# A change to a kernel

A Trainium2 kernel in Tile. Each change is traced through the code before it is run; then its result is given, and at the end why.

## The inputs

From the reference program:

~~~python
kernel_name = 'mk_decoder_preln_d4_seqx_r8_5da453'
~~~

The reference program's inputs, by name, type and shape:

~~~text
x: float32 [32, 128, 128]
ctx_1024: float32 [32, 128, 128]
mask_BxS2_ik0: int32 [32, 128]
mask_BxSxS2_fk0: float32 [32, 128, 128]
L0_attn_in_proj_w: float32 [800, 128]
L0_attn_conv_w: float32 [512, 4]
L0_attn_conv_b: float32 [512]
L0_attn_dt_bias: float32 [32]
L0_attn_A_log: float32 [32]
L0_attn_D_skip: float32 [32]
L0_attn_norm_w: float32 [256]
L0_attn_out_proj_w: float32 [128, 256]
L0_attn_ln_w: float32 [128]
L0_attn_ln_b: float32 [128]
L0_xattn_Wq1: float32 [128, 512]
L0_xattn_Wk1: float32 [128, 512]
L0_xattn_Wv1: float32 [128, 512]
L0_xattn_Wk2: float32 [128, 512]
L0_xattn_Wv2: float32 [128, 512]
L0_xattn_Wo: float32 [512, 128]
L0_xattn_bo: float32 [128]
L0_ffn_gate_w: float32 [16, 128]
L0_ffn_gate_bias: float32 [16]
L0_ffn_Wg: float32 [16, 64, 128]
L0_ffn_Wu: float32 [16, 64, 128]
L0_ffn_Wd: float32 [16, 128, 64]
L0_ffn_Ws_g: float32 [128, 128]
L0_ffn_Ws_u: float32 [128, 128]
L0_ffn_Ws_d: float32 [128, 128]
L1_attn_Wc_down: float32 [128, 64]
L1_attn_Wq_up: float32 [64, 128]
L1_attn_Wkv_up: float32 [64, 16]
L1_attn_Wc_proj: float32 [128, 128]
L1_xattn_Wq: float32 [128, 128]
L1_xattn_bq: float32 [128]
L1_xattn_Wk: float32 [128, 128]
L1_xattn_bk: float32 [128]
L1_xattn_Wv: float32 [128, 128]
L1_xattn_bv: float32 [128]
L1_xattn_Wo: float32 [128, 128]
L1_xattn_bo: float32 [128]
L1_ffn_rw1: float32 [128, 128]
L1_ffn_rb1: float32 [128]
L1_ffn_rw2: float32 [128, 8]
L1_ffn_rb2: float32 [8]
L1_ffn_ew1: float32 [8, 128, 256]
L1_ffn_eb1: float32 [8, 256]
L1_ffn_ew2: float32 [8, 256, 128]
L1_ffn_eb2: float32 [8, 128]
L2_attn_wq: float32 [128, 128]
L2_attn_bq: float32 [128]
L2_attn_wk: float32 [128, 128]
L2_attn_bk: float32 [128]
L2_attn_wv: float32 [128, 128]
L2_attn_bv: float32 [128]
L2_xattn_wq: float32 [128, 128]
L2_xattn_wk: float32 [128, 128]
L2_xattn_wv: float32 [128, 128]
L2_xattn_fc_w: float32 [128, 128]
L2_xattn_fc_b: float32 [128]
L2_xattn_rel_table: float32 [511, 16]
L2_ffn_Wr: float32 [128, 8]
L2_ffn_Wu: float32 [7, 128, 512]
L2_ffn_Wg: float32 [7, 128, 512]
L2_ffn_Wd: float32 [7, 512, 128]
L2_ffn_Wu_s: float32 [128, 512]
L2_ffn_Wg_s: float32 [128, 512]
L2_ffn_Wd_s: float32 [512, 128]
L3_attn_key_param: float32 [1, 32, 128]
L3_attn_Wq: float32 [128, 128]
L3_attn_bq: float32 [128]
L3_attn_Wk: float32 [128, 128]
L3_attn_bk: float32 [128]
L3_attn_Wv: float32 [128, 128]
L3_attn_bv: float32 [128]
L3_attn_Wo: float32 [128, 128]
L3_attn_bo: float32 [128]
L3_xattn_Wout: float32 [128, 128]
L3_xattn_bout: float32 [128]
L3_ffn_weight_q: int8 [128, 128]
L3_ffn_weight_scale: float32 [128]
L3_ffn_bias: float32 [128]
~~~

## The kernel

This version passes the check below. Parts that the changes do not touch are left out, as marked.

~~~python
from contextlib import ExitStack
import numpy as np
import concourse.bacc as bacc
import concourse.bass as bass
import concourse.tile as tile
from concourse import mybir
from concourse.bass_utils import run_bass_kernel_spmd
F32 = mybir.dt.float32
BF16 = mybir.dt.bfloat16
I32 = mybir.dt.int32
I8 = mybir.dt.int8
AF = mybir.ActivationFunctionType
# ... lines 13 to 15 left out
B, S, D = 32, 128, 128
VALS = 6
CBLS = 4
HALF = B * S // 2
G = 8
J = 4
UNIT = 1536
EPS = 1e-5
# ... lines 24 to 26 left out
        self.at, self.parts, self.n = {}, [], 0
# ... lines 28 to 30 left out
        self.at[name] = (a.shape[0], self.n, a.shape[1])
        self.parts.append(a)
        self.n += a.shape[1]
    def array(self, rows=128):
# ... lines 35 to 38 left out
    def view(self, t, name, rows=None):
        r, c, n = self.at[name]
        return t[0 : rows or r, c : c + n]
def constants():
# ... lines 43 to 62 left out
    c.add("nhalf", np.full((128, 4), -0.5))
# ... lines 64 to 72 left out
def layout(i):
    first, small, rows, wide = Columns(), Columns(), Columns(), Columns()
    w = i["L0_attn_in_proj_w"].T
    first.add("zd", np.concatenate([w[:, :256], w[:, 768:]], 1))
    first.add("xbc", w[:, 256:768])
    first.add("out", split(i["L0_attn_out_proj_w"].T))
# ... lines 79 to 81 left out
    first.add("D", split(np.repeat(i["L0_attn_D_skip"], 8)[:, None]))
# ... lines 83 to 95 left out
    for name in ("L2_attn_bv", "L3_attn_bv"):
        rows.add(name, i[name][None])
# ... lines 98 to 104 left out
    for name in ("Wq", "Wk", "Wv", "Wo"):
        w = i["L1_xattn_" + name].T
        small.add("x1_" + name, w)
        small.add("a3_" + name, i["L3_attn_" + name])
    for name in ("wq", "wk", "wv"):
        small.add("a2_" + name, i["L2_attn_" + name].T)
        w = i["L2_xattn_" + name].T
        small.add("x2_" + name, w)
    small.add("x2_fc", i["L2_xattn_fc_w"].T)
    small.add("f2_Wr", i["L2_ffn_Wr"])
    small.add("a3_kp", i["L3_attn_key_param"][0].T)
    small.add("x3_W", i["L3_xattn_Wout"].T)
# ... lines 117 to 123 left out
    small.add("f0_gate", i["L0_ffn_gate_w"].T)
    small.add("f0_sg", i["L0_ffn_Ws_g"].T)
    small.add("f0_su", i["L0_ffn_Ws_u"].T)
    small.add("f0_sd", i["L0_ffn_Ws_d"].T)
# ... lines 128 to 136 left out
    up = i["L1_ffn_ew1"].transpose(1, 0, 2).reshape(128, 2048)
    down = split(i["L1_ffn_ew2"].reshape(2048, 128))
    unit(up[:, :1024])
    unit(up[:, 1024:], down[:, :512])
    unit(down[:, 512:])
    shared = (i["L2_ffn_Wu_s"], i["L2_ffn_Wg_s"], split(i["L2_ffn_Wd_s"]))
    unit(*shared)
    experts = [(i["L2_ffn_Wu"][e], i["L2_ffn_Wg"][e], split(i["L2_ffn_Wd"][e])) for e in range(7)] + [shared]
    experts = np.concatenate([np.concatenate(parts, 1) for parts in experts], 0)
    return first, small, wide, rows, np.concatenate(units, 1), experts
class Ordered:
# ... lines 148 to 151 left out
    def __getattr__(self, name):
        f = getattr(self.engine, name)
        def call(*args, **kwargs):
            d = f(*args, **kwargs)
            if self.kept:
                if self.last is not None:
                    info = mybir.DependencyInfo(mybir.DependencyClass.NoSync, mybir.DependencyReason.DATA)
                    self.tc.add_manual_dep(d.ins, self.last.name, info, reason="the order of the program")
                self.last = d.ins
            return d
        return call
def program(ctx, tc, cols, x, ctxt, mask, drop, dfirst, dsmall, dwide, drows, dunits, dexperts, dconst, drel, dwq, out):
    nc = tc.nc
    V, A, T = (Ordered(tc, engine) for engine in (nc.vector, nc.scalar, nc.tensor))
    P, SY = nc.gpsimd, nc.sync
    cfirst, csmall, cwide, crows, cconst = cols
    const = ctx.enter_context(tc.tile_pool(name="const", bufs=1))
    units = ctx.enter_context(tc.tile_pool(name="units", bufs=4))
    big = ctx.enter_context(tc.tile_pool(name="big", bufs=1))
    mid = ctx.enter_context(tc.tile_pool(name="mid", bufs=1))
    sm = ctx.enter_context(tc.tile_pool(name="sm", bufs=4))
    dram = ctx.enter_context(tc.tile_pool(name="dram", bufs=1, space=bass.MemoryType.DRAM))
    pp = ctx.enter_context(tc.tile_pool(name="pp", bufs=2, space=PSUM))
    def ps(shape=(128, 512), dtype=F32):
        return pp.tile(list(shape), dtype, tag="ps", name="ps", bufs=2)
    def two(shape=(128, 2, 512)):
        return pp.tile(list(shape), F32, tag="two", name="two", bufs=2)
# ... lines 179 to 184 left out
    def gmid(shape=(128, 512), dtype=F32):
        return mid.tile(list(shape), dtype, tag="gmid", name="gmid", bufs=10)
    def bmid(shape=(128, 512)):
        return mid.tile(list(shape), F32, tag="bmid", name="bmid", bufs=5)
    def small(*shape):
        n = int(np.prod(shape))
        return sm.tile([128, *shape], F32, tag=f"s{n}", name="s", bufs=4 if n < 128 else 2)
    def follow(*engines):
        for e in (V, A, T):
            e.keep(e in engines)
    def mm(o, lhsT, rhs, start=True, stop=True):
        T.matmul(o, lhsT=lhsT, rhs=rhs, start=start, stop=stop)
    def turn_over(o, t):
        T.transpose(o, t, ident)
# ... lines 199 to 206 left out
    def evac(o, p):
        turn[0] ^= 1
        if turn[0]:
            A.copy(o, p)
# ... lines 211 to 213 left out
    K = {n: cconst.view(cs, n) for n in cconst.at}
    ident = K["ident"]
    xg = []
    for i in range(G):
        t = const.tile([128, J, D], F32, name=f"x{i}")
        SY.dma_start(out=t, in_=x[i * J : i * J + J].rearrange("b s d -> s b d"))
        xg.append(t)
# ... lines 221 to 229 left out
    A.dma_start(out=ws, in_=dsmall)
# ... lines 231 to 234 left out
    U = {}
    def load_units(*which):
        for u in which:
            t = units.tile([128, UNIT], F32, tag="unit", name=f"u{u}")
            SY.dma_start(out=t, in_=dunits[:, u * UNIT : (u + 1) * UNIT])
            U[u] = t
    ones1 = K["ones"][0:1, :]
    ones4 = K["ones4"]
# ... lines 243 to 245 left out
    V.tensor_copy(identb, ident)
    causal, acausal = (const.tile([128, n], BF16, name=name) for n, name in ((128, "causal"), (64, "acausal")))
    V.tensor_copy(causal, K["causal"])
# ... lines 249 to 254 left out
    def load_ctx(i):
        t = gmid((128, J, D))
# ... lines 257 to 264 left out
    def norm(src, o, by=None, by2=None):
        st, mv, rs = small(J, 6), small(J, 2), small(J)
        for j in range(J):
            V.bn_stats(st[:, j, :], src[:, j, :])
        for j in range(J):
            V.bn_aggr(mv[:, j, :], st[:, j, :])
        if by is not None:
            P.tensor_tensor(rs, mv[:, :, 1], by2, ALU.mult)
            P.tensor_scalar(rs, rs, EPS, None, ALU.add)
        else:
            P.tensor_scalar(rs, mv[:, :, 1], EPS, None, ALU.add)
        P.tensor_tensor(rs, rs, K["nhalf"], ALU.pow)
        if by is not None:
            P.tensor_tensor(rs, rs, by, ALU.mult)
        for j in range(J):
            V.tensor_scalar(o[:, j, :], src[:, j, :], mv[:, j, 0:1], rs[:, j : j + 1], ALU.subtract, ALU.mult)
    def norm_act(src, o):
        st, mv, rs, sh = small(J, 6), small(J, 2), small(J), small(J)
        for j in range(J):
            V.bn_stats(st[:, j, :], src[:, j, :])
        for j in range(J):
            V.bn_aggr(mv[:, j, :], st[:, j, :])
        V.tensor_scalar(rs, mv[:, :, 1], EPS, None, ALU.add)
        P.tensor_tensor(rs, rs, K["nhalf"], ALU.pow)
        yield
        V.scalar_tensor_tensor(sh, mv[:, :, 0], -1.0, rs, ALU.mult, ALU.mult)
        for j in range(J):
            A.activation(o[:, j, :], src[:, j, :], AF.Identity, bias=sh[:, j : j + 1], scale=rs[:, j : j + 1])
        yield
    def layernorm_act(i):
        xn = mid.tile([128, J, D], F32, tag="xn", name="xn", bufs=2)
        steps = norm_act(xg[i], xn)
        next(steps)
        yield
        next(steps)
        xnT = mid.tile([128, 512], F32, tag="xnT", name="xnT", bufs=2)
        transposed(xn, xnT, A.copy)
        yield xnT
    def layernorm(i, xn=None, xnT=None):
        if xn is None:
            xn = mid.tile([128, J, D], F32, tag="xn", name="xn", bufs=2)
            xnT = mid.tile([128, 512], F32, tag="xnT", name="xnT", bufs=2)
        norm(xg[i], xn)
        transposed(xn, xnT, A.copy)
        return xn, xnT
    def normed(i):
        xn = mid.tile([128, J, D], F32, tag="xn", name="xn", bufs=2)
        st, mv, rs = small(J, 6), small(J, 2), small(J)
        for j in range(J):
            V.bn_stats(st[:, j, :], xg[i][:, j, :])
        for j in range(J):
            V.bn_aggr(mv[:, j, :], st[:, j, :])
        P.tensor_scalar(rs, mv[:, :, 1], EPS, None, ALU.add)
        P.tensor_tensor(rs, rs, K["nhalf"], ALU.pow)
        for j in range(J):
            P.tensor_scalar(xn[:, j, :], xg[i][:, j, :], mv[:, j, 0:1], rs[:, j : j + 1], ALU.subtract, ALU.mult)
        return xn
    def turned_over(xn):
        xnT = mid.tile([128, 512], F32, tag="xnT", name="xnT", bufs=2)
        return transposed(xn, xnT, A.copy)
    def add_x(i, p):
        V.tensor_tensor(xg[i], xg[i], p, ALU.add)
    def add_out(i, oT):
        o = bmid()
        evac(o, oT)
        p = ps((128, J, 128))
# ... lines 331 to 349 stand in the diff
            V.tensor_copy(part, w)
            if n < 2:
                V.tensor_tensor(w, w, part, ALU.subtract)
    def part_tiles():
        tiles = [sm.tile([128, J, 128], BF16, tag="cbl", name="wparts", bufs=CBLS) for _ in range(2)]
        for t in tiles:
            P.memset(t, 0.0)
        return tiles
    def part_weights(t, cw, e):
        parts3(cw, [t[:, :, n * e : n * e + e] for n in range(3)])
        return t
    def by_expert(t):
        p = ps((128, 512), BF16)
        for j in range(J):
            T.transpose(p[:, j * 128 : (j + 1) * 128], t[:, j, :], identb)
        o = gmid((128, 512), BF16)
        V.tensor_copy(o, p)
        return o
    def picks(e):
        f, o = small(e), mid.tile([128, e], BF16, tag="pick", name="pick", bufs=1)
        V.tensor_tensor(f, ident[:, 0:e], ident[:, e : 2 * e], ALU.add)
        V.tensor_tensor(o, f, ident[:, 2 * e : 3 * e], ALU.add)
        return o
    def expand_keys(w, src, bias=None):
        o = gbig((128, 4, 512))
        p, k = ps(), bmid()
        mm(p, w, src)
        if bias is None:
            A.copy(k, p)
        else:
            A.activation(k, p, AF.Identity, bias=bias)
        for n in range(4):
            P.tensor_scalar(o[:, n, :], k, K["n4"][:, n : n + 1], None, ALU.mult)
        return o
# ... lines 384 to 391 left out
    def attention16(*layers):
        held, probs, turned, outs, ahead = {}, {}, {}, {}, {}
        groups = len(layers) * G
        def scores(n):
            g, j = n // J, n % J
            _, scale, extra, _, _, rel, own = layers[g // G]
            qT, keys = held[g]["q"], held[g]["k"]
            cols_j = slice(j * 128, (j + 1) * 128)
            nm = small(16)
            pr = probs[n] = bbig((128, 16, 128))
            halves = [two((128, 2, 4, 128)) for _ in range(2)]
            terms = [extra(g % G, j, r) for r in range(4)]
            for r in range(4):
                rows = slice(32 * r, 32 * r + 32)
                mm(halves[r // 2][:, r % 2], qT[rows, cols_j], keys[rows, :, cols_j], True, not terms[r])
# ... lines 407 to 410 left out
            for half in range(2):
                src = halves[half].rearrange("p r n k -> p (r n) k")
                eight = slice(8 * half, 8 * half + 8)
                if rel is not None:
# ... lines 415 to 419 left out
                if joint:
                    at = slice(4 * joint[0], 4 * joint[-1] + 4)
                    heads = slice(8 * half + at.start, 8 * half + at.stop)
                    V.tensor_tensor(pr[:, heads, :], src[:, at, :], bc(nm[:, heads], 2, 128), ALU.subtract)
                for r in range(2):
                    if own[2 * half + r]:
                        heads = slice(8 * half + 4 * r, 8 * half + 4 * r + 4)
                        V.tensor_scalar(nm[:, heads], nm[:, heads], -scale, None, ALU.mult)
            def exponentials(half):
                joint = [r for r in range(2) if not own[2 * half + r]]
                if joint:
                    heads = slice(8 * half + 4 * joint[0], 8 * half + 4 * joint[-1] + 4)
# ... lines 432 to 438 left out
        def transposes(n, half):
            if half == 0:
                turned[n] = bbig((128, 16, 128))
            for r in (2 * half, 2 * half + 1):
# ... lines 443 to 445 left out
                A.copy(turned[n][:, 4 * r : 4 * r + 4, :], t)
            if half:
                probs.pop(n)
        def weighted(n):
            g, j = n // J, n % J
            values, prT = held[g]["v"], turned.pop(n)
            if j == 0:
                outs[g] = gmid()
            yd = acc((128, 2, 128))
            for side in range(2):
                for k in range(4):
                    for r in range(4):
                        mm(yd[32 * r : 32 * r + 32, side], ones4[:, k * 32 : k * 32 + 32] if side else values(j, r, k),
# ... lines 459 to 464 left out
        def step(g):
            if g < groups:
# ... lines 467 to 469 left out
                next(ahead[g], None)
        def lead():
            for _ in range(5):
# ... lines 473 to 480 left out
        def run(others, then):
            follow(T, A, V)
            for n in range(groups * J + 2):
                go_round(n, others, then)
            follow()
        def go_round(n, others, then):
# ... lines 487 to 499 left out
            if g + 1 >= groups or (j == 3 and g + 2 == groups):
                next(then, None)
# ... lines 502 to 507 left out
            next(others, None)
# ... lines 509 to 512 left out
    def project(i, yT, wo, bo):
# ... lines 514 to 516 left out
        if bo is not None:
            P.tensor_tensor(xg[i], xg[i], bc(bo, 1, J), ALU.add)
        add_x(i, p)
    def linearT(w, src, bias=None, scale=1.0):
        p = ps()
        mm(p, w, src)
        o = gmid()
        if bias is not None:
# ... lines 525 to 528 left out
    def head_values(src, w, bv):
        p, f = ps((128, J, 128)), bmid((128, J, 128))
        for j in range(J):
            mm(p[:, j], src[:, j * 128 : (j + 1) * 128], w)
        A.copy(f, p)
        tiles = []
        for j in range(J):
            v, fj = values_tile(), f[:, j].rearrange("p (r n e) -> p r n e", r=4, n=4)
            if bv is None:
# ... lines 538 to 542 left out
    def layer0(lead):
# ... lines 544 to 546 left out
        for b in range(2):
            block = W0["out"][:, b * 128 : b * 128 + 128]
            V.tensor_scalar(block, block, W0["norm_w"][:, b : b + 1], None, ALU.mult)
        V.tensor_scalar(W0["D"], W0["D"], 0.25, None, ALU.mult)
        kept = [gbig((128, 2, 1024)) for _ in range(3)]
# ... lines 552 to 555 left out
        for n in range(2):
            t = kept[0][:, n].rearrange("p (j s r c) -> p j s r c", j=J, s=2, r=4)
            for token, side, at in ((0, 0, 0), (64, 0, 8), (0, 1, 16)):
                one = bc(bc(ident[:, token : token + 1], 1, J), 2, 4)
                P.tensor_copy(t[:, :, side, :, at : at + 8], one.to_broadcast([128, J, 4, 8]))
# ... lines 561 to 565 left out
        norms, zs, convs, dts, fronts, mids, sums, offs, outs, late = {}, {}, {}, {}, {}, {}, {}, {}, {}, {}
        def conv(g, c):
            p, x = ps((128, J, 128)), bmid((128, J, 128))
            mm(flat(p), W0["xbc"][:, c * 128 : (c + 1) * 128], norms[g])
            A.copy(x, p)
            yield
            o = gmid((128, J, 128))
# ... lines 573 to 584 left out
        def gate(g, b):
            p, z, t = ps((128, J, 128)), mid.tile([128, J, 128], F32, tag="val", name="z", bufs=VALS), bmid((128, J, 128))
            mm(flat(p), W0["zd"][:, b * 128 : b * 128 + 128], norms[g])
            A.copy(z, p)
# ... lines 589 to 593 left out
        def normalize(src, o, by=None, by2=None):
            st, mv, rs, sh = small(J, 6), small(J, 2), small(J), small(J)
            for j in range(J):
                V.bn_stats(st[:, j, :], src[:, j, :])
            for j in range(J):
                V.bn_aggr(mv[:, j, :], st[:, j, :])
            if by is not None:
                V.tensor_tensor(rs, mv[:, :, 1], by2, ALU.mult)
                V.tensor_scalar(rs, rs, EPS, None, ALU.add)
            else:
                V.tensor_scalar(rs, mv[:, :, 1], EPS, None, ALU.add)
            P.tensor_tensor(rs, rs, K["nhalf"], ALU.pow)
            yield
            if by is not None:
                V.tensor_tensor(rs, rs, by, ALU.mult)
            V.scalar_tensor_tensor(sh, mv[:, :, 0], -1.0, rs, ALU.mult, ALU.mult)
            yield
            for j in range(J):
                A.activation(o[:, j, :], src[:, j, :], AF.Identity, bias=sh[:, j : j + 1], scale=rs[:, j : j + 1])
            yield
        def entry(g):
            xn = mid.tile([128, J, D], F32, tag="xn", name="xn", bufs=2)
            for _ in normalize(xg[g], xn):
                yield
            P.tensor_tensor(xg[g], xg[g], xn, ALU.add)
            norms[g] = transposed(xn, mid.tile([128, 512], F32, tag="xnT", name="xnT", bufs=2), A.copy)
            yield
        def decays(g):
            xnT, side = norms[g], sides[g % 2]
# ... lines 623 to 646 left out
        def first(n):
            i, j = n // J, n % J
            side, B, C = sides[i % 2], convs[i, 2], convs[i, 3]
# ... lines 650 to 672 left out
        def second(n):
            _, _, cbl, right = fronts[n]
# ... lines 675 to 677 left out
            for r in range(4):
                rows = slice(32 * r, 32 * r + 24)
# ... lines 680 to 688 left out
        def third(n):
# ... lines 690 to 694 left out
            for b in range(2):
                for k in range(4):
                    for r in range(4):
                        for ch in range(2):
                            rows = slice(64 * ch, 64 * ch + 64)
# ... lines 700 to 708 left out
        def joined(g):
# ... lines 710 to 715 left out
                    V.scalar_tensor_tensor(y[:, :, at], convs[g, b][:, :, at], W0["D"][:, b : b + 1], sums[g][ch][:, b], ALU.mult, ALU.add)
# ... lines 717 to 737 left out
            rs, r2 = small(J), small(J)
            V.tensor_scalar(rs, msp, 1.0 / 256, 1e-5, ALU.mult, ALU.add)
            V.reciprocal(r2, rs)
            P.tensor_tensor(rs, rs, K["nhalf"], ALU.pow)
# ... lines 742 to 843 left out
    def layer1():
# ... lines 845 to 874 left out
        def scores(n, c2):
# ... lines 876 to 880 left out
            for c in (2 * c2, 2 * c2 + 1):
                for half in range(2):
                    rows = slice(64 * half, 64 * half + 64)
# ... lines 884 to 990 left out
    def layer2():
        wg, wu, wd = U[2], U[3], U[4]
        heads = {}
        def front(i):
# ... lines 995 to 1022 left out
            sel = first_k(sf, 16, 4)
            V.tensor_tensor(sel, sel, sc, ALU.mult)
            tot = small(J)
# ... lines 1026 to 1029 left out
            V.tensor_tensor(sel, sel, bc(tot, 2, 16), ALU.mult)
            P.tensor_tensor(xg[i], xg[i], xn, ALU.add)
            heads[i] = xnT, part_weights(wparts[i % 2], sel, 16)
            yield
        def run(then):
            pick = gmid((128, 16, 64), BF16)
# ... lines 1036 to 1039 left out
        def group(i, cwT, pick, then):
            xnT = heads.pop(i)[0]
            oT = acc()
            def up(c):
                block = slice(c * 128, (c + 1) * 128)
                pa = two()
                ph, pu = pa[:, 0], pa[:, 1]
                mm(ph, wg[:, block] if c < 8 else W["f0_sg"], xnT)
                mm(pu, wu[:, block] if c < 8 else W["f0_su"], xnT)
                h = bmid()
                A.activation(h, ph, AF.Silu)
# ... lines 1051 to 1056 left out
            h = up(0)
            for c in range(9):
                block = slice(c * 128, (c + 1) * 128)
                nxt = up(c + 1) if c < 8 else None
                mm(oT, wd[:, block] if c < 8 else W["f0_sd"], h, c == 0, c == 8)
                h = nxt
                if c == 0 and i + 1 < G:
                    for _ in front(i + 1):
                        pass
                if c > 1 and i + 1 == G:
                    next(then, None)
            if i + 1 < G:
                cwT = by_expert(heads[i + 1][1])
            add_out(i, oT)
            return cwT
        return front(0), run
    def layer3():
        def before(i, h):
# ... lines 1075 to 1080 left out
            lat = gmid((64, 512))
            A.copy(lat, p[0:64, :])
# ... lines 1083 to 1095 left out
            A.copy(f, pv)
# ... lines 1097 to 1099 left out
    def layer4():
        masks = {}
        V.tensor_scalar(W["L1_xattn_bq"], W["L1_xattn_bq"], 8**-0.5, None, ALU.mult)
        def before(i, h):
            mi = gmid((128, J * S), I32)
# ... lines 1105 to 1107 left out
            mb = masks[i] = gmid((128, J * S), BF16)
# ... lines 1109 to 1116 left out
        def extra(i, j, r):
            row = slice(32 * r, 32 * r + 1)
            return ((onesb[row, :], bc(masks[i][row, j * S : (j + 1) * S], 1, 4), True),)
        return before, 1.0, extra, W["x1_Wo"], WW["L1_xattn_bo"], None, (0, 0, 0, 1)
    def layer5():
        heads = {}
        def front(i):
# ... lines 1124 to 1126 left out
            else:
                xn = mid.tile([128, J, D], F32, tag="xn", name="xn", bufs=2)
                norm(xg[i], xn)
# ... lines 1130 to 1135 left out
            hT = gmid()
            if i == 0:
                t = bmid()
# ... lines 1139 to 1142 left out
            else:
                A.activation(hT, p, AF.Silu, bias=W["L1_ffn_rb1"])
# ... lines 1145 to 1150 left out
            sel = first_k(l, 8, 2)
            V.tensor_reduce(m, l, AX.X, ALU.max)
            V.tensor_tensor(l, l, bc(m, 2, 8), ALU.subtract)
            A.activation(l, l, AF.Exp)
            V.tensor_tensor(sel, sel, l, ALU.mult)
            V.tensor_reduce(m, sel, AX.X, ALU.add)
            V.reciprocal(m, m)
            V.tensor_tensor(sel, sel, bc(m, 2, 8), ALU.mult)
            P.tensor_tensor(xg[i], xg[i], xn, ALU.add)
            heads[i] = xnT, part_weights(wparts[i % 2], sel, 8)
            yield
        def setup():
            pick = picks(8)
            eb2 = W["f1_eb2"]
            eb2_rest, eb2_parts = bmid((128, 128)), gmid((128, 3, 128), BF16)
# ... lines 1166 to 1169 left out
        def lead():
            yield from front(0)
            setup()
            yield
        def run(first, then):
            ups = [U[5][:, e * 128 : (e + 1) * 128] for e in range(8)] + [U[6][:, e * 128 : (e + 1) * 128] for e in range(8)]
            downs = [U[6][:, 1024 + e * 128 : 1152 + e * 128] for e in range(4)]
            downs += [U[7][:, e * 128 : (e + 1) * 128] for e in range(12)]
# ... lines 1178 to 1186 left out
        def group(i, wT, ups, downs, pick, eb2_parts, others):
            xnT = heads.pop(i)[0]
            oT = acc()
            def up(e):
                pw = ps()
                mm(pw, bc(pick[:, e], 1, 128), wT)
                pa = two()
                hs = []
                for c in range(2 * e, 2 * e + 2):
                    ph = pa[:, c % 2]
                    mm(ph, ups[c], xnT)
                    h = bmid()
                    A.activation(h, ph, AF.Silu, bias=W["f1_eb1"][:, c : c + 1])
# ... lines 1200 to 1202 left out
            hs = up(0)
            for e in range(8):
                nxt = up(e + 1) if e < 7 else None
# ... lines 1206 to 1208 left out
                if e == 0 and i + 1 < G:
                    for _ in front(i + 1):
                        pass
                else:
                    for steps in others:
                        next(steps, None)
# ... lines 1215 to 1218 left out
            add_out(i, oT)
            return wT
        def one_head(i):
            xn, xnT = gmid((128, J, D)), gmid()
            norm(xg[i], xn)
            yield
            transposed(xn, xnT, A.copy)
# ... lines 1226 to 1232 left out
            v = gmid((128, J, 128))
            A.copy(v, pv)
            yield
            s = acc((128, J, 128))
            for j in range(J):
                cols_j = slice(j * 128, (j + 1) * 128)
                mm(s[:, j, :], qT[:, cols_j], kT[:, cols_j])
            m, rec = small(J), small(J)
            pr, prT = gmid((128, J, 128)), gmid()
            V.tensor_reduce(m, s, AX.X, ALU.max)
            V.tensor_tensor(pr, s, bc(m, 2, 128), ALU.subtract)
# ... lines 1244 to 1247 left out
            transposed(pr, prT, A.copy)
# ... lines 1249 to 1252 left out
            for j in range(J):
                V.scalar_tensor_tensor(xg[i][:, j, :], o[:, j, :], rec[:, j : j + 1], xg[i][:, j, :], ALU.mult, ALU.add)
# ... lines 1255 to 1272 left out
        first2, third = (big.tile([128, n, 2048], BF16, tag="bbig", name="rels", bufs=4) for n in (2, 1))
        rels = [first2[:, 0], first2[:, 1], third[:, 0]]
        yield
        parts3(flat(rel), rels)
        for c in range(4):
            yield
            p = ps()
            for n in range(3):
                mm(p, flip, rels[n][:, c * 512 : c * 512 + 512], n == 0, n == 2)
            evac(flat(turned[:, 4 * c : 4 * c + 4]), p)
    def layer8(side):
        N = G // 2
        TOKENS = (256, 128)[side]
        TILES = (HALF + 7 * (TOKENS - 1)) // TOKENS
        E = D + 1
        xs = dram.tile([TILES * TOKENS + HALF, E], F32, name=f"xs{side}", tag=f"xs{side}")
        ys = dram.tile([HALF + TILES * TOKENS, D], F32, name=f"ys{side}", tag=f"ys{side}")
        xs_rows = xs[0 : TILES * TOKENS].rearrange("(p n) e -> p n e", p=128)
        rows = TILES * TOKENS // 128
        number = small(rows)
        V.tensor_scalar(number[:, 0:1], K["row"], float(rows), float(HALF), ALU.mult, ALU.add)
        V.tensor_scalar(number, K["count"][:, 0:rows], number[:, 0:1], None, ALU.add)
        part = rows // 2
        for a in range(0, rows, part):
            empty = bbig((128, part, E))
            P.memset(empty, 0.0)
            V.tensor_copy(empty[:, :, D].bitcast(I32), number[:, a : a + part])
            SY.dma_start(out=xs_rows[:, a : a + part], in_=empty)
            if a == 0:
                SY.dma_start(out=ys[0:HALF].rearrange("(p n) d -> p n d", p=128), in_=empty[:, 0:1, 0:D].to_broadcast([128, HALF // 128, D]))
        xn_all = bbig((128, N, J, E))
        own = small(N * J)
        V.tensor_scalar(own, K["count"][:, 0 : N * J], 128.0, K["row"], ALU.mult, ALU.add)
        V.tensor_copy(xn_all.rearrange("p n j e -> p (n j) e")[:, :, D].bitcast(I32), own)
# ... lines 1307 to 1315 stand in the diff
                sums["l"] = acc((128, N * J, 8))
            for j in range(J):
                mm(sums["l"][:, i * J + j, :], xnTs[i][:, j * 128 : (j + 1) * 128], W["f2_Wr"])
        def route():
            lg = sums.pop("l")
            l, m = bmid((128, N * J, 8)), small(N * J)
# ... lines 1322 to 1344 stand in the diff
            V.tensor_scalar(nt, nt, rnd, rnd, ALU.add, ALU.subtract)
# ... lines 1346 to 1391 stand in the diff
            P.indirect_dma_start(out=w, out_offset=None, in_=dexperts,
                                 in_offset=bass.IndirectOffsetOnAxis(ap=wrow[:, t : t + 1], axis=0))
            ins[t] = w
        def rows(t):
            xt = sm.tile([128, half, E], F32, tag="cbl", name="xt", bufs=CBLS)
            SY.dma_start(out=xt, in_=xs[t * TOKENS : t * TOKENS + TOKENS].rearrange("(a p) e -> p a e", p=128))
            at = sm.tile([128, half], I32, tag="at", name="at", bufs=8)
            P.tensor_copy(at, xt[:, :, D].bitcast(I32))
            ins[t] = ins[t], xt, at
        def up(t):
            w, xt, at = ins.pop(t)
            p = ps((128, TOKENS))
            for a in range(half):
                T.transpose(p[:, a * 128 : a * 128 + 128], xt[:, a, 0:D], ident)
            xT = mid.tile([128, TOKENS], F32, tag="val", name="xT", bufs=VALS)
            A.copy(xT, p)
            hs = []
            for c2 in range(2):
                pa = two((128, 2, 2, TOKENS))
                for part in range(2):
                    for c in range(2):
                        block = slice(part * 512 + (2 * c2 + c) * 128, part * 512 + (2 * c2 + c) * 128 + 128)
                        mm(pa[:, part, c], w[:, block], xT)
                h = mid.tile([128, 2, TOKENS], F32, tag="val", name="h", bufs=VALS)
                A.activation(h, pa[:, 1], AF.Silu)
                V.tensor_tensor(h, h, pa[:, 0], ALU.mult)
                hs.append(h)
            mids[t] = w, hs, at
        def down(t):
            w, hs, at = mids.pop(t)
            p = acc((128, half, D))
            for a in range(half):
                for c in range(4):
                    mm(p[:, a], hs[c // 2][:, c % 2, a * 128 : a * 128 + 128], w[:, 1024 + c * 128 : 1152 + c * 128], c == 0, c == 3)
            yt = sm.tile([128, half, D], F32, tag="dts", name="yt", bufs=2)
            A.copy(yt, p)
            for a in range(half):
                d = P.indirect_dma_start(out=ys, out_offset=bass.IndirectOffsetOnAxis(ap=at[:, a : a + 1], axis=0), in_=yt[:, a],
                                         in_offset=None)
                tc.add_to_no_dep_group(f"results{side}", d.ins)
                tc.declare_no_dep(d.ins, group=f"results{side}", reason="every row has a place of its own")
        def collect(i):
            got = gmid((128, J, D))
            SY.dma_start(out=got, in_=ys[i * J * S : (i + 1) * J * S].rearrange("(j s) d -> s j d", s=S))
            g = side * N + i
            for j in range(J):
                V.scalar_tensor_tensor(xg[g][:, j, :], got[:, j], ww2[:, i * J + j : i * J + j + 1], xg[g][:, j, :], ALU.mult, ALU.add)
        def pieces():
            xTs, pas, hs, ps_x, ps_y, ats = {}, {}, {}, {}, {}, {}
            def early(k):
                if 0 <= k - 2 < TILES:
                    h = hs[k - 2] = mid.tile([128, 4, TOKENS], F32, tag="val", name="h", bufs=VALS)
                    A.activation(h, pas[k - 2][1][:, 1], AF.Silu)
                if 0 <= k - 1 < TILES:
                    xT = xTs[k - 1] = mid.tile([128, TOKENS], F32, tag="val", name="xT", bufs=VALS)
                    A.copy(xT, ps_x.pop(k - 1))
                if 0 <= k - 4 < TILES:
                    yt = sm.tile([128, D], F32, tag="dts", name="yt", bufs=2)
                    A.copy(yt, ps_y.pop(k - 4))
                    d = P.indirect_dma_start(out=ys, out_offset=bass.IndirectOffsetOnAxis(ap=ats.pop(k - 4), axis=0), in_=yt, in_offset=None)
                    tc.add_to_no_dep_group(f"results{side}", d.ins)
                    tc.declare_no_dep(d.ins, group=f"results{side}", reason="every row has a place of its own")
            def late(k):
                if k + 3 < TILES:
                    load(k + 3)
                if k + 3 == TILES:
                    load_units(8)
                if k + 2 < TILES:
                    rows(k + 2)
                if 0 <= k - 2 < TILES:
                    w, pa = pas[k - 2]
                    V.tensor_tensor(hs[k - 2], hs[k - 2], pa[:, 0], ALU.mult)
                if 0 <= k - 3 < TILES:
                    w, _ = pas.pop(k - 3)
                    h = hs.pop(k - 3)
                    p = ps_y[k - 3] = acc((128, D))
                    for c in range(4):
                        mm(p, h[:, c], w[:, 1024 + c * 128 : 1152 + c * 128], c == 0, c == 3)
                if 0 <= k - 1 < TILES:
                    w, _, at = ins.pop(k - 1)
                    ats[k - 1] = at
                    xT, pa = xTs.pop(k - 1), two((128, 2, 4, TOKENS))
                    for part in range(2):
                        for c in range(4):
                            mm(pa[:, part, c], w[:, part * 512 + c * 128 : part * 512 + c * 128 + 128], xT)
                    pas[k - 1] = w, pa
                if k < TILES:
                    p = ps_x[k] = ps((128, TOKENS))
                    T.transpose(p, ins[k][1][:, 0, 0:D], ident)
            blocks = [(i, c) for i in range(N) for c in range(4)]
            ps_h, h_s, outs, ps_o = {}, {}, {}, {}
            def early_shared(k):
                if 0 <= k - 1 < len(blocks):
                    h = h_s[k - 1] = mid.tile([128, 512], F32, tag="val", name="h", bufs=VALS)
                    A.activation(h, ps_h[k - 1][:, 1], AF.Silu)
                if 0 <= k - 3 < len(blocks) and blocks[k - 3][1] == 3:
                    o = outs[k - 3] = mid.tile([128, 512], F32, tag="val", name="h", bufs=VALS)
                    A.copy(o, sums.pop(blocks[k - 3][0]))
            def late_shared(k):
                if 0 <= k - 1 < len(blocks):
                    V.tensor_tensor(h_s[k - 1], h_s[k - 1], ps_h.pop(k - 1)[:, 0], ALU.mult)
                if k - 4 in ps_o:
                    add_x(side * N + blocks[k - 4][0], ps_o.pop(k - 4))
                if k - 3 in outs:
                    o, p = outs.pop(k - 3), ps((128, J, 128))
                    for j in range(J):
                        T.transpose(p[:, j, :], o[:, j * 128 : (j + 1) * 128], ident)
                    ps_o[k - 3] = p
                if 0 <= k - 2 < len(blocks):
                    i, c = blocks[k - 2]
                    if c == 0:
                        sums[i] = acc()
                    mm(sums[i], U[8][:, 1024 + c * 128 : 1152 + c * 128], h_s.pop(k - 2), c == 0, c == 3)
                if k < len(blocks):
                    i, c = blocks[k]
                    pa = ps_h[k] = two()
                    for part in range(2):
                        mm(pa[:, part], U[8][:, part * 512 + c * 128 : part * 512 + c * 128 + 128], xnTs[i])
                    if c == 3:
                        xnTs.pop(i)
                if k - 2 == len(blocks) - 1:
                    U.pop(8)
            for k in range(TILES + 4):
                yield lambda k=k: early(k), lambda k=k: late(k)
            for k in range(len(blocks) + 4):
# ... lines 1517 to 1548 stand in the diff
            if t + 3 < TILES:
                load(t + 3)
            if t + 2 < TILES:
                rows(t + 2)
            if t + 1 < TILES:
# ... lines 1554 to 1560 stand in the diff
        for i in range(N):
            collect(i)
        def start():
            load2(0)
            load2(1)
            load2(2)
            rows2(0)
            rows2(1)
        beside.append(start)
        beside.extend(pieces())
    def layer9():
        p = ps()
        mm(p[:, 0:32], W["a3_Wk"], W["a3_kp"])
        kf = const.tile([128, 32], F32, name="kf")
        A.activation(kf, p[:, 0:32], AF.Identity, bias=W["L3_attn_bk"])
        kb = const.tile([128, 16, 32], F32, name="kb")
        V.tensor_tensor(kb, bc(kf, 1, 16), bc(K["hm16"], 2, 32), ALU.mult)
        kf4 = const.tile([128, 4, 32], F32, name="kf4")
        V.tensor_copy(kf4, bc(kf, 1, 4))
        p = ps((128, 128))
        mm(p, flat(kf4), W["a3_Wv"], True, False)
        mm(p, ones1, WR["L3_attn_bv"], False, True)
        vb = const.tile([128, 4, 4, 8], F32, name="vb")
        for c in range(4):
            V.tensor_tensor(vb[:, c], p[:, 32 * c : 32 * c + 32].rearrange("p (h e) -> p h e", h=4), bc(K["m4"], 2, 8), ALU.mult)
        zs, ordered = {}, {}
        def scores(i):
            steps = norm_turned(i, WW["L3_attn_bo"])
            next(steps)
            yield
            next(steps)
            yield
            xnT = next(steps)
            yield
# ... lines 1595 to 1597 left out
            for part in range(2):
                p = two()
# ... lines 1600 to 1606 left out
        def sort(i, n):
# ... lines 1608 to 1611 left out
            if d < p:
                A.copy(b[:, :, 0:d], a[:, :, 0:d])
                A.copy(b[:, :, 2 * p - d :], a[:, :, 2 * p - d :])
# ... lines 1615 to 1620 left out
        def attend(i):
            z, top, sTs, aTs = zs[i], ordered[i], {}, {}
            def turn_top(c):
                t = ps()
                for j in range(J):
                    T.transpose(t[:, j * 128 : (j + 1) * 128], top[:, j * 512 + c * 128 : j * 512 + c * 128 + 128], ident)
                sTs[c] = bmid()
                A.activation(sTs[c], t, AF.Identity, bias=K["minus"])
            def lower(c):
                tau, m, sT = small(J, 4), acc((128, J, 4, 32)), sTs.pop(c)
                for j in range(J):
                    mm(m[:, j].rearrange("p h k -> p (h k)"), sT[:, j * 128 : (j + 1) * 128], K["means"])
                V.tensor_reduce(tau, m, AX.X, ALU.max)
                part = z[:, :, c * 128 : c * 128 + 128].rearrange("p j (h k) -> p j h k", k=32)
                P.tensor_tensor(part, part, bc(tau, 3, 32), ALU.subtract)
            def turn_z(c):
                t = ps()
                for j in range(J):
                    T.transpose(t[:, j * 128 : (j + 1) * 128], z[:, j, c * 128 : (c + 1) * 128], ident)
                aTs[c] = bmid()
# ... lines 1641 to 1662 left out
            yT = gmid()
            A.copy(yT, yT_ps)
            yield
            by = yT.rearrange("p (n l) -> p l n", l=16)
            rows = gbig((32, 16, 16, 8))
            for c in range(0, 4, 2):
                t = two((32, 8, 128))
                for n in range(8):
                    T.transpose(t[:, n, :], by[:, 4 * c + n, :], ident)
                A.copy(rows[:, :, 4 * c : 4 * c + 8, :], t.rearrange("p l (h e) -> p h l e", h=16))
                yield
            t = ps((128, 16, J, 8))
            for h in range(16):
                T.transpose(t[:, h].rearrange("p j l -> p (j l)"), rows[:, h].rearrange("p l e -> p (l e)"), ident[0:32, 0:32])
            yT = gmid((128, J, 16, 8))
            for j in range(J):
                A.copy(yT[:, j], t[:, :, j])
# ... lines 1680 to 1685 left out
        for _ in scores(0):
            pass
        rest, total = [*queue], len(queue)
        done = {}
        def go(key):
# ... lines 1691 to 1693 left out
            next(done[key], None)
# ... lines 1695 to 1706 left out
        follow(T, A, V)
        for slot, (i, n, todo) in enumerate(schedule):
            if slot == G * 15:
                follow()
# ... lines 1711 to 1724 left out
    def norm_turned(i, bo):
        xn, xnT = (mid.tile(shape, F32, tag=tag, name=tag, bufs=2) for shape, tag in (([128, J, D], "xn"), ([128, 512], "xnT")))
        steps = norm_act(xg[i], xn)
        next(steps)
        yield
        next(steps)
        P.tensor_tensor(xg[i], xg[i], bc(bo, 1, J), ALU.add)
        yield
        transposed(xn, xnT, A.copy)
        yield xnT
    def layer10(i):
        E = P if i < G - 1 else V
        c, dm = load_ctx(i), gmid((128, J, D))
        SY.dma_start(out=dm, in_=drop[i * J : i * J + J].rearrange("b q k -> q b k"))
        steps = norm_turned(i, WW["L3_xattn_bout"])
        next(steps)
        yield
        next(steps)
        yield
        xnT = next(steps)
        yield
        s = ps((128, J, 128))
        for j in range(J):
            cols_j = slice(j * 128, (j + 1) * 128)
            mm(s[:, j, :], xnT[:, cols_j], ctxT[i][:, cols_j])
        m, den, rec = small(J), small(J), small(J)
        pr = bmid((128, J, 128))
# ... lines 1752 to 1761 left out
        prT = bmid()
        transposed(pr, prT, A.copy)
        yield
        o = ps()
        for j in range(J):
            cols_j = slice(j * 128, (j + 1) * 128)
            mm(o[:, cols_j], c[:, j, :], prT[:, cols_j])
        yT = gmid()
        A.copy(yT, o)
# ... lines 1771 to 1774 left out
        for j in range(J):
            V.scalar_tensor_tensor(xg[i][:, j, :], p[:, j, :], rec[:, j : j + 1], xg[i][:, j, :], ALU.mult, ALU.add)
        yield
    def layer11(i):
        rnd = 1.5 * 2.0**23
        E = P if i < G - 1 else V
        xn = mid.tile([128, J, D], F32, tag="xn", name="xn", bufs=2)
        steps = norm_act(xg[i], xn)
        next(steps)
        yield
        next(steps)
        P.tensor_tensor(xg[i], xg[i], bc(WW["qbias"], 1, J), ALU.add)
        yield
        am, inv = small(J), small(J)
        V.tensor_reduce(am, xn, AX.X, ALU.max, apply_absolute_value=True)
# ... lines 1790 to 1792 left out
        q, qb = bmid((128, J, D)), gmid((128, J, D), BF16)
# ... lines 1794 to 1796 left out
        E.tensor_scalar(qb, q, rnd, rnd, ALU.add, ALU.subtract)
        yield
        t = ps((128, 512), BF16)
        for j in range(J):
            T.transpose(t[:, j * 128 : (j + 1) * 128], qb[:, j, :], identb)
        qT = gmid((128, 512), BF16)
        A.copy(qT, t)
        yield
        p = ps((128, J, 128))
        o = bmid((128, J, D))
# ... lines 1807 to 1810 left out
        V.tensor_tensor(xg[i], xg[i], o, ALU.add)
        SY.dma_start(out=out[i * J : i * J + J].rearrange("b s d -> s b d"), in_=xg[i])
# ... lines 1813 to 1832 left out
def kernel(**inputs):
    i = {k: np.asarray(v) for k, v in inputs.items()}
    first, small, wide, rows, units, experts = layout(i)
# ... lines 1836 to 1862 left out
~~~

## The check

Each version is built for the chip and then run in the instruction-level simulator with its race detector on. The run must end, and the outputs must be finite and agree with the reference within bounds. A version can fail by a data race, a semaphore race, a deadlock, NaN or inf, wrong values, a read of memory that it has not written, or a refusal by the build. The simulator fills memory that was never written with NaN and refuses most reads of bytes that still belong to an earlier tile. Tile gives a tile its slot at its first write; tiles of one tag take their slots in the order in which the code first writes them, while other ready work may be reordered; a deadlock over slots is found when the kernel is built. The race detector takes semaphore waits and drains, with what follows from them, as order. Queue order serves between TensorE's matmuls and transposes, except in the row-tile case below; on another engine it does not order a compute instruction's write after an earlier compute instruction's read, whatever the distance. It also counts as data races, when nothing orders them, two engines on one PSUM bank and 32-partition quadrant, reads included; two matmuls from different row tiles of one tiling mode into one bank and quadrant; and two Pool instructions in which different Q7 cores both read or both write the same 16 partitions, the cores being counted from each operand's start partition. A wait on an engine's compute instruction covers its earlier compute instructions. Most reads of SBUF or PSUM bytes last written under another tensor's name are refused, padding included.

## Change 1, to the kernel above

~~~diff
--- before.py
+++ after.py
@@ -331,19 +331,27 @@
         for j in range(J):
             T.transpose(p[:, j, :], o[:, j * 128 : (j + 1) * 128], ident)
         add_x(i, p)
-    def first_k(v, e, k, sel=None, n=J):
+    def first_k_steps(v, e, k, sel, n):
         tile_of = bmid if n * e * e <= 512 else bbig
         gt, eq = tile_of((128, n, e, e)), tile_of((128, n, e, e))
         other, own = bc(v, 2, e), bc(v, 3, e)
         V.tensor_tensor(gt, other, own, ALU.is_gt)
+        yield
         V.tensor_tensor(eq, other, own, ALU.is_equal)
+        yield
         tri = bc(K[f"tri{e}"], 1, n).rearrange("p a (i j) -> p a i j", i=e)
         V.tensor_tensor(eq, eq, tri, ALU.mult)
+        yield
         V.tensor_tensor(gt, gt, eq, ALU.add)
         rank = small(n, e)
-        sel = small(n, e) if sel is None else sel
+        yield
         V.tensor_reduce(rank, gt, AX.X, ALU.add)
         V.tensor_scalar(sel, rank, k - 0.5, None, ALU.is_lt)
+        yield
+    def first_k(v, e, k, sel=None, n=J):
+        sel = small(n, e) if sel is None else sel
+        for _ in first_k_steps(v, e, k, sel, n):
+            pass
         return sel
     def parts3(w, parts):
         for n, part in enumerate(parts):
@@ -1307,9 +1315,23 @@
         ssel = sm.tile([128, N * J, 8], F32, tag="ssel", name="ssel", bufs=2)
         ww2, pos = (sm.tile([128, N * J], dtype, tag=name, name=name, bufs=2) for name, dtype in (("ww2", F32), ("pos", I32)))
         wrow = sm.tile([128, TILES], I32, tag="wrow", name="wrow", bufs=2)
-        xnTs, sums, ins, mids = {}, {}, {}, {}
+        xnTs, sums, ins, mids, norms, blocks = {}, {}, {}, {}, {}, {}
         def ready(i):
             norm(xg[side * N + i], xn_all[:, i, :, 0:D])
+        def ready_first(i):
+            if i == 0:
+                norms.update(mv=small(N, J, 2), rs=small(N, J))
+            x, st, mv, rs = xg[side * N + i], small(J, 6), norms["mv"][:, i], norms["rs"][:, i]
+            for j in range(J):
+                V.bn_stats(st[:, j, :], x[:, j, :])
+            for j in range(J):
+                V.bn_aggr(mv[:, j, :], st[:, j, :])
+            V.tensor_scalar(rs, mv[:, :, 1], EPS, None, ALU.add)
+            P.tensor_tensor(rs, rs, K["nhalf"], ALU.pow)
+        def ready_second(i):
+            x, mv, rs = xg[side * N + i], norms["mv"][:, i], norms["rs"][:, i]
+            for j in range(J):
+                V.tensor_scalar(xn_all[:, i, j, 0:D], x[:, j, :], mv[:, j, 0:1], rs[:, j : j + 1], ALU.subtract, ALU.mult)
         def gate(i):
             xnTs[i] = transposed(xn_all[:, i, :, 0:D], gmid(), A.copy)
             if i == 0:
@@ -1322,23 +1344,27 @@
             V.tensor_reduce(m, lg, AX.X, ALU.max)
             V.tensor_tensor(l, lg, bc(m, 2, 8), ALU.subtract)
             A.activation(l, l, AF.Exp)
+            yield
             V.tensor_reduce(m, l, AX.X, ALU.add)
             V.reciprocal(m, m)
             V.tensor_tensor(l, l, bc(m, 2, 8), ALU.mult)
-            first_k(l, 8, 1, ssel, N * J)
+            yield
+            yield from first_k_steps(l, 8, 1, ssel, N * J)
             V.tensor_scalar(l, l, 2.0, None, ALU.mult)
             V.tensor_tensor(l, ssel, l, ALU.mult)
             V.tensor_reduce(ww2, l[:, :, 0:7], AX.X, ALU.add)
+            yield
         def place():
             flat_sel = ssel.rearrange("p c e -> p (c e)")
             p = ps((128, 2, N * J * 8))
             mm(p[:, 0], K["upper"], flat_sel)
             mm(p[:, 1], K["ones"], flat_sel)
-            tot, ends, keep8 = (bmid((128, 8, N * J)) for _ in range(3))
+            tot, ends, keep8 = (gmid((128, 8, N * J)) for _ in range(3))
             V.tensor_copy(tot, p[:, 1].rearrange("p (c e) -> p e c", e=8))
             P.memset(keep8, 1.0)
             P.memset(keep8[:, :, 0:1], 0.0)
             V.tensor_tensor_scan(flat(ends), flat(keep8), flat(tot), 0.0, ALU.mult, ALU.add)
+            yield
             rnd = 1.5 * 2.0**23
             nt, bt = small(8), small(8)
             V.tensor_scalar(nt, ends[:, :, N * J - 1], TOKENS / 2 - 0.5, 1.0 / TOKENS, ALU.add, ALU.mult)
@@ -1346,46 +1372,59 @@
             below = small(8, 8)
             V.tensor_tensor(below, bc(nt, 1, 8), K["tri8"].rearrange("p (i j) -> p i j", i=8), ALU.mult)
             V.tensor_reduce(bt, below, AX.X, ALU.add)
+            yield
             V.tensor_tensor(ends, ends, tot, ALU.subtract)
             first = small(8)
             V.tensor_scalar(first, bt, float(TOKENS), -1.0, ALU.mult, ALU.add)
             V.memset(first[:, 7:8], TILES * TOKENS - 1.0)
             V.tensor_tensor(ends, ends, bc(first, 2, N * J), ALU.add)
-            spot = bmid((128, N * J, 8))
+            spot = gmid((128, N * J, 8))
             V.tensor_tensor(spot, p[:, 0].rearrange("p (c e) -> p c e", e=8), ends.rearrange("p e c -> p c e"), ALU.add)
             V.tensor_tensor(spot, spot, ssel, ALU.mult)
+            yield
             posf = small(N * J)
             V.tensor_reduce(posf, spot, AX.X, ALU.add)
             V.tensor_copy(pos, posf)
+            yield
             V.tensor_tensor(bt, bt, nt, ALU.add)
-            past = bmid((128, TILES, 7))
+            past = gmid((128, TILES, 7))
             V.tensor_tensor(past, bc(K["count"][:, 0:TILES], 2, 7), bc(bt[:, 0:7], 1, TILES), ALU.is_ge)
             ef = small(TILES)
             V.tensor_reduce(ef, past, AX.X, ALU.add)
             V.tensor_scalar(ef, ef, 6.0, 128.0, ALU.min, ALU.mult)
             V.tensor_tensor(wrow, ef, K["row"].to_broadcast([128, TILES]), ALU.add)
+            yield
         def send(c):
             at = bass.IndirectOffsetOnAxis(ap=pos[:, c : c + 1], axis=0)
             d = P.indirect_dma_start(out=xs, out_offset=at, in_=xn_all[:, c // J, c % J, :], in_offset=None)
             tc.add_to_no_dep_group(f"rows{side}", d.ins)
             tc.declare_no_dep(d.ins, group=f"rows{side}", reason="every token has a row of its own")
-        def shared(i, c):
+        def shared_up(i, c):
+            block = slice(c * 128, (c + 1) * 128)
+            pa = two()
+            mm(pa[:, 0], U[8][:, 0:512][:, block], xnTs[i])
+            mm(pa[:, 1], U[8][:, 512:1024][:, block], xnTs[i])
+            blocks[i, c] = pa, bmid()
+            A.activation(blocks[i, c][1], pa[:, 1], AF.Silu)
+        def shared_gate(i, c):
+            pa, h = blocks[i, c]
+            V.tensor_tensor(h, h, pa[:, 0], ALU.mult)
+        def shared_down(i, c):
+            _, h = blocks.pop((i, c))
             if c == 0:
                 sums[i] = acc()
-            w8 = U[8]
-            block = slice(c * 128, (c + 1) * 128)
-            pa = two()
-            mm(pa[:, 0], w8[:, 0:512][:, block], xnTs[i])
-            mm(pa[:, 1], w8[:, 512:1024][:, block], xnTs[i])
-            h = bmid()
-            A.activation(h, pa[:, 1], AF.Silu)
-            V.tensor_tensor(h, h, pa[:, 0], ALU.mult)
-            mm(sums[i], w8[:, 1024:1536][:, block], h, c == 0, c == 3)
+            mm(sums[i], U[8][:, 1024:1536][:, c * 128 : (c + 1) * 128], h, c == 0, c == 3)
             if c == 3:
-                add_out(side * N + i, sums.pop(i))
                 xnTs.pop(i)
+                o = sums["o"] = bmid()
+                A.copy(o, sums.pop(i))
                 if i == N - 1:
                     U.pop(8)
+        def shared_add(i):
+            o, p = sums.pop("o"), ps((128, J, 128))
+            for j in range(J):
+                T.transpose(p[:, j, :], o[:, j * 128 : (j + 1) * 128], ident)
+            add_x(side * N + i, p)
         half = TOKENS // 128
         def load(t):
             w = units.tile([128, UNIT], F32, tag="unit", name="we")
@@ -1517,32 +1556,53 @@
                 yield lambda k=k: early_shared(k), lambda k=k: late_shared(k)
             for i in range(N):
                 yield lambda: None, lambda i=i: collect(i)
-        return ready, gate, route, place, send, shared, load, rows, up, down, collect, TILES, pieces
+        shared = shared_up, shared_gate, shared_down, shared_add
+        return (ready, ready_first, ready_second), gate, route, place, send, shared, load, rows, up, down, collect, TILES, pieces
     beside = []
     def layer8_first():
         N = G // 2
         ready, gate, route, place, send, shared, load, rows, up, down, collect, TILES, _ = layer8(0)
         ready2, gate2, route2, place2, send2, _, load2, rows2, *_, pieces = layer8(1)
+        shared_up, shared_gate, shared_down, shared_add = shared
         for i in range(N):
-            ready(i)
+            ready[0](i)
             gate(i)
-        route()
-        place()
-        for i in range(N):
-            ready2(i)
-        for c in range(N * J):
-            send(c)
-        load(0)
-        load(1)
-        load(2)
-        rows(0)
-        rows(1)
-        for i in range(N):
-            for c in range(4):
-                shared(i, c)
+        def pieces_of_routing():
+            for i in range(N):
+                ready2[1](i)
+                yield
+            yield from route()
+            yield from place()
+            load(0)
+            load(1)
+            load(2)
+            for c in range(N * J):
+                send(c)
+            rows(0)
+            rows(1)
+            for i in range(N):
+                ready2[2](i)
+                yield
+        routing = pieces_of_routing()
+        blocks = [(i, c) for i in range(N) for c in range(4)]
+        follow(T, A, V)
+        for k in range(len(blocks) + 2):
+            if k < len(blocks):
+                shared_up(*blocks[k])
+            next(routing, None)
+            if k > 1 and blocks[k - 2][1] == 3:
+                shared_add(blocks[k - 2][0])
+            if k and k <= len(blocks):
+                shared_down(*blocks[k - 1])
+            if k < len(blocks):
+                shared_gate(*blocks[k])
+        for _ in routing:
+            pass
+        follow()
         for i in range(N):
             gate2(i)
-        route2()
+        for _ in route2():
+            pass
         later = [lambda c=c: send2(c) for c in range(N * J)]
         up(0)
         for t in range(TILES):
@@ -1554,7 +1614,8 @@
                 up(t + 1)
             down(t)
             if t == 0:
-                place2()
+                for _ in place2():
+                    pass
             for _ in range(2 if t > 1 else 0):
                 if later:
                     later.pop(0)()
~~~

### Trace

1. The diff, hunk by hunk.
 - `first_k` is split into the generator `first_k_steps`, with `sel` passed in. Tiles: `gt`, `eq` (bmid or bbig) and `rank` (tag `s{n*e}`).
 - `ready_first`/`ready_second` are new, with `norms["mv"]` (tag s32) and `norms["rs"]` (s16) kept for a whole half.
 - `route` and `place` become generators. `tot`, `ends`, `keep8`, `spot` and `past` move from bmid (5 slots) to gmid (10).
 - `shared` is split into up, gate, down and add, with `blocks` and `sums["o"]`. The PSUM tags are `two`, `acc` and `ps`.
 - `layer8` returns tuples for `ready` and `shared`.
 - `layer8_first` runs an 18-round pipeline under `follow(T, A, V)`. `route2` and `place2` are drained by loops.

2. `first_k`. Callers pass (sf,16,4) and (l,8,2) and take the default `sel = small(n, e)`, now created before `rank`. Does that swap slots? `rank` is still written first by `V.tensor_reduce(rank, ...)`, then `sel`; a slot is taken at the first write, so the order is as before. The wrapper drains every yield, so `sel` is complete on return.

3. Rounds by hand. N=4, so there are 16 blocks and k runs 0..17. Routing: k=0..3 `ready2[1](0..3)`; k=4 route up to `A.activation(l, l, AF.Exp)`; k=5 sum and normalise; k=6 gt; k=7 eq; k=8 tri; k=9 add; k=10 rank and `ssel`; k=11 `ww2`; k=12 place's matmuls and scan; k=13 nt, bt; k=14 `spot`; k=15 `pos`; k=16 `wrow`; k=17 loads, sends, rows and `ready2[2](0)`. The closing `for _ in routing` does groups 1..3. So `wrow` precedes `load` and `pos` precedes `send`, and all `ready2[2]` calls precede `gate2`.

4. `norms`. Who writes before the reads? `ready_first(0)` creates both tiles. For each i, bn_aggr writes `mv[:, i, j, :]`, V writes `rs[:, i]`, and P raises it to the power with `K["nhalf"]` of shape [128,4], matching [128,4]. `ready_second(i)` reads column i only, after that. The input `xg[4..7]` is not altered in between: `shared_add` touches `xg[0..3]`. The values equal what `norm` gave. The D column of `xn_all` was written when `layer8` was called, and `0:D` leaves it alone.

5. Small tags. s16 (4 slots): `rs` kept, `m` (k=4..5), `posf` (k=15): at most two live at once. s32: `mv` only. s8: `nt`, `bt`, `first`, three of 4. s24: `st`, rotating. s128 (2 slots): `rank`. No tag of these runs out while `mv` and `rs` are held.

6. bmid, 5 slots. `l` is live k=4..11; `h_k` is written by `shared_up(k)` while `h_{k-1}` lives until `shared_down`; `o` lives from `shared_down` of c=3 to `shared_add` next round. At k=5: `l`, `h5`, `h4`, and `o` for group 0 make four. At k=4, `shared_down(0,3)` writes `o` while `l` and `h4` live: three. `gt` and `eq` have n·e·e = 1024 > 512, so they are bbig, as before: two `xn_all` plus these two fill 4 slots.

7. gmid, 10 slots. Four `xnTs`, then `tot`, `ends`, `keep8` is seven, `spot` eight, `past` nine, even if none were released. In the second half `place2` meets `gate2`'s four `xnTs`: nine again, and `up`/`down` use val, cbl and dts. Each moved tile holds at most 154 floats (22·7), within 512. Tiles still held from earlier layers lie in unseen lines; the printed ones of layer5 have their last readers before.

8. PSUM. `two`, 2 slots: `pa_k` is read by Silu and by `shared_gate(k)` in the same round, so one is live and the next waits at most for that gate. `ps`, 2 slots: place's `p` lives k=12..14, and `shared_add` falls at k=5, 9, 13, 17, so at k=13 both are in use, and `add_x` frees one in that round. `acc`: is there a third wanted? `sums["l"]` is read last at k=4; `sums[0]` starts at k=1 and is copied out at k=4; `sums[1]` starts at k=5, when both are free. The copy `acc` count is printed nowhere, but two suffice here.

9. Does the forced order make a cycle? T in round k: up(k), place's matmuls, the transposes of `o`, down(k-1). V: routing, `add_x`, gate(k). A: Silu(k), Exp, copy of `o`. Down(k-1) needs gate(k-1), which lies a round earlier on V. The transposes need A's copy from round k-1. At k=12 `V.tensor_copy(tot, ...)` needs matmuls that T reaches after up(12), and up(12) needs a `two` slot freed by gate(10) at the latest. V at k=5 needs Exp, which A reaches after Silu(4). Every edge points back in program order, so there is no cycle. `P.memset(keep8...)` is outside the ordering, yet takes its gmid slot after `tot`, and depends on nothing later.

10. Units, 4 slots: `U[8]` plus `load(0..2)` is four. `U.pop(8)` comes at k=16, and `load(3)` comes in the later loop. `xnTs.pop(i)` happens in `shared_down(i,3)` at round 4i+4, after `shared_up(i,3)` at 4i+3, so no later reader exists.

11. Order in memory. `send` reads `xn_all` of side 0, written by `ready[0]`; the no-dependency group `rows0` covers only the sends, so `rows(0)` still waits for them as a read of `xs`. Moving the loads before the sends crosses no shared bytes. The two halves of `p` lie in one bank (1 KiB); per the Trainium skill's PSUM page a second `first_mm` clears bits, not data, and neither group accumulates further. Silu and the gate on `pa` are ordered through `h`, and `pa[:,0]` and `pa[:,1]` are separate 2 KiB banks.

12. Python names. `route` and `place` are drained at every printed call; `ready[0]`, `ready2[1]` and `ready2[2]` match the tuple; `pieces` has its own local `blocks`. `rows2, *_, pieces` still lands on the same positions. `sums["o"]` does not collide with the integer keys.

13. Operands. The moved tiles are SBUF with V and P only; P touches no PSUM. `add_out`'s alternating `evac` becomes `A.copy`, legal either way since `evac` may use either engine.

14. Weighing: no certain fault and no likely one was met. The riskiest new access is place's `p` and `ends` held across rounds beside `shared_add` under forced order; the second `ps` slot and `add_x(side * N + i, p)` in the same round close it. What remains is slot use by unseen lines. The forecast is that it passes.

Verdict before the run: it passes the check (chance of passing: 84 in 100).

### Result

The version passed the check.

## Why change 1 passed

A near version deadlocked:

~~~text
DeadlockException: Deadlock detected!
Tile s_22120 (needed by I-22122, InstTensorScalarPtr from kernel.py::155) is waiting for a slot of tag 's8' of pool 'sm' (bufs=4); all of that tag's slots are held by s_21928, s_21947, s_21968, s_21988.
If the tiles on a line above must be live at the same time, raise bufs= for their tag or give some of them another tag.
  line 1919, in kernel: with tile.TileContext(nc) as tc, ExitStack() as ctx:
~~~

From that version to this one:

~~~diff
--- before.py
+++ after.py
@@ -1320,5 +1320,7 @@
             norm(xg[side * N + i], xn_all[:, i, :, 0:D])
         def ready_first(i):
-            x, (st, mv, rs) = xg[side * N + i], (small(J, 6), small(J, 2), small(J))
+            if i == 0:
+                norms.update(mv=small(N, J, 2), rs=small(N, J))
+            x, st, mv, rs = xg[side * N + i], small(J, 6), norms["mv"][:, i], norms["rs"][:, i]
             for j in range(J):
                 V.bn_stats(st[:, j, :], x[:, j, :])
@@ -1327,7 +1329,6 @@
             V.tensor_scalar(rs, mv[:, :, 1], EPS, None, ALU.add)
             P.tensor_tensor(rs, rs, K["nhalf"], ALU.pow)
-            norms[i] = mv, rs
         def ready_second(i):
-            x, (mv, rs) = xg[side * N + i], norms.pop(i)
+            x, mv, rs = xg[side * N + i], norms["mv"][:, i], norms["rs"][:, i]
             for j in range(J):
                 V.tensor_scalar(xn_all[:, i, j, 0:D], x[:, j, :], mv[:, j, 0:1], rs[:, j : j + 1], ALU.subtract, ALU.mult)
~~~

The likeliest break was a slot tag filled by tiles that outlive many rounds. `ready2[1](i)` runs in rounds 0 to 3, but `ready2[2](i)`, which last reads those statistics, starts in round 17. Between them `place` needs three tiles of tag s8: `nt`, `bt` and `first`.

In the near version each group's `mv` was `small(J, 2)`, 4·2 = 8 floats, so tag s8 with `bufs=4`. Four groups kept in `norms[i]` filled it. The message says just that: four holders, and a fifth s8 tile wanted by an `InstTensorScalarPtr`, likely the `V.tensor_scalar` that first writes `nt`. Under `follow(T, A, V)` VectorE keeps program order, so the reads in `ready_second` that would free a slot come after the waiting write: a cycle.

The passing version writes `norms.update(mv=small(N, J, 2), rs=small(N, J))`: one 32-float tile (s32) and one 16-float tile (s16) for the second half, the only one whose `ready_first` is called. Tag s8 is left to `place`, which takes three of four slots; in s16, `rs` shares four slots with the short-lived `m` and `posf`.

The deciding rule comes from the code and the message: the tag follows the element count (`tag=f"s{n}"`), and a tile waits when all slots of its tag are held.

On a chip. No chip run of this version is shown, and a pass in the simulator leaves that open.

The trace in hindsight. The forecast was right. Step 5 decided it: it put the held `mv` in s32 and `rs` in s16, and counted `nt`, `bt`, `first` as three of four s8 slots; step 3 gave the rounds over which they are held. Recounted, both agree with the code. Step 14 names the held PSUM tile `p` and `ends` as the riskiest access, whereas the near run shows it was the kept statistics; step 5 had already closed that. Step 7 left gmid tiles of earlier layers to unseen lines, and step 8 left the number of `acc` slots so; the pass settles that neither deadlocks in the build.

To carry over. When a change splits a helper so that its small tiles live across later work, count the held tiles per tag, with the tag worked out from the shape, and add the tiles of that tag that the work between must write before the release.
